# A change to a kernel

A Trainium2 kernel in raw Bass. Each change is traced through the code before it is run; then its result is given, and at the end why.

## The inputs

From the reference program:

~~~python
kernel_name = 'mk_vit_tower_cls_d1_tok_img1024_r4_ad4f4f'
~~~

The reference program's inputs, by name, type and shape:

~~~text
x: float32 [32, 64, 256, 4]
cls_tok: float32 [1, 1, 256]
L0_tok_Wq_w: float32 [64, 64]
L0_tok_Wq_b: float32 [64]
L0_tok_Wk_w: float32 [64, 64]
L0_tok_Wk_b: float32 [64]
L0_tok_Wv_w: float32 [64, 64]
L0_tok_Wv_b: float32 [64]
L0_tok_w_bias: float32 [256, 256]
L0_tok_out_w: float32 [256, 256]
L0_tok_out_b: float32 [256]
L0_tok_ln_g: float32 [256]
L0_tok_ln_b: float32 [256]
L0_tok_local_mask: bool [256, 256]
L0_attn_basis_q: float32 [32, 256]
L0_attn_phase_q: float32 [256, 32]
L0_attn_amp_q: float32 [256, 32]
L0_attn_basis_k: float32 [32, 256]
L0_attn_phase_k: float32 [256, 32]
L0_attn_amp_k: float32 [256, 32]
L0_attn_basis_v: float32 [32, 256]
L0_attn_phase_v: float32 [256, 32]
L0_attn_amp_v: float32 [256, 32]
L0_attn_basis_o: float32 [32, 256]
L0_attn_phase_o: float32 [256, 32]
L0_attn_amp_o: float32 [256, 32]
L0_ffn_w12: float32 [8, 512, 256]
L0_ffn_w3: float32 [8, 256, 256]
L0_ffn_shared_w1: float32 [1024, 256]
L0_ffn_shared_w2: float32 [1024, 256]
L0_ffn_shared_w3: float32 [256, 1024]
L0_ffn_router_w: float32 [8, 256]
L0_ffn_expert_bias: float32 [8]
~~~

## The kernel

This version passes the check below. Parts that the changes do not touch are left out, as marked.

~~~python
from contextlib import ExitStack
import numpy as np
import concourse.bass as bass
from concourse import mybir
F32 = mybir.dt.float32
F32R = mybir.dt.float32r
U8 = mybir.dt.uint8
ALU = mybir.AluOpType
ACT = mybir.ActivationFunctionType
AX_X = mybir.AxisListType.X
B, C, L, H = 32, 64, 256, 4
D = C * H
P = 128
LT = L // P
FT = D // P
NH, HD, HARM = 16, 16, 32
SLOT = 32
G = NH * SLOT // P
# ... lines 19 to 32 left out
TWO_PI_2 = float(np.float32(0.0019350051879882812))
TWO_PI_3 = float(2 * np.pi - TWO_PI_1 - TWO_PI_2)
ROUND = 12582912.0
def build(nc, a, out):
    with ExitStack() as whole:
        def sem(name):
            return whole.enter_context(nc.semaphore(name))
# ... lines 40 to 42 left out
        eye = whole.enter_context(nc.sbuf_tensor("eye", [P, P], F32))
        mhalf = whole.enter_context(nc.sbuf_tensor("mhalf", [P, 2], F32))
        ps = whole.enter_context(nc.psum_tensor("ps", [P, 8, 512], F32))
        with ExitStack() as ctx:
            stage_a(nc, ctx, sem, a, hscr, mv3, rs3, eye, mhalf, ps)
        with ExitStack() as ctx:
            stage_b(nc, ctx, sem, a, out, hscr, mv3, rs3, eye, ps)
def stage_a(nc, ctx, sem, a, hscr, mv3, rs3, eye, mhalf, ps):
    def sb(name, shape, dt=F32):
        return ctx.enter_context(nc.sbuf_tensor(name, shape, dt))
    pT = sb("pT", [P, NH, LT, N])
    spare = pT[:].rearrange("p h t l -> p (h t l)")
    at = [0]
    def temp(*shape):
        at[0] += int(np.prod(shape))
        assert at[0] <= NH * LT * N
        names = "abc"[:len(shape)]
        return spare[:, at[0] - int(np.prod(shape)):at[0]].rearrange(
            "p (%s) -> p %s" % (" ".join(names), " ".join(names)), **dict(zip(names, shape)))
    wbT, mskf = temp(LT, L), temp(LT, L)
# ... lines 63 to 72 stand in the diff
    lng = sb("lng", [P, LT * D])
    lnb = sb("lnb", [P, LT * D])
    basT = sb("basT", [P, FT, 3 * HARM])
    basoT = sb("basoT", [P, FT, HARM])
# ... lines 77 to 83 left out
    cls32 = sb("cls32", [P, D])
    clsst = sb("clsst", [1, 6])
    clsmv = sb("clsmv", [1, 2])
    clsrs = sb("clsrs", [1, 1])
# ... lines 88 to 93 stand in the diff
    h2 = sb("h2", [P, LT, D])
    rbc = sb("rbc", [3 * HARM, NH])
    ek = sb("ek", [P, LT, D])
    ekv = sb("ekv", [P, LT, D])
    tq = sb("tq", [P, FT, L])
    rden = sb("rden", [P, FT, L])
    y1 = sb("y1", [P, FT, L])
    yT = sb("yT", [P, FT, L])
# ... lines 102 to 114 left out
    khi = [sb("khi%d" % p, [P, FT, NP], F32R) for p in range(2)]
    klo = [sb("klo%d" % p, [P, FT, NP], F32R) for p in range(2)]
    q2 = [sb("q2_%d" % p, [P, G2, NP], F32R) for p in range(2)]
    km = [sb("km_%d" % p, [P, G2, 2, NP], F32R) for p in range(2)]
# ... lines 119 to 125 stand in the diff
    mx = sb("mx", [P, LT, NH])
    pc = [sb("pc%d" % p, [NH, N]) for p in range(2)]
    pcr = [sb("pcr%d" % p, [NH, N]) for p in range(2)]
    og = sb("og", [P, G, N])
    rc = sb("rc", [P, LT * NH])
    on = sb("on", [P, LT, D])
    onT = sb("onT", [P, FT, L])
    ro = sb("ro", [P, L])
    clso = sb("clso", [P, G, B])
    (c_load, c_set, d_step, half_ok, mask_ok, wb_ok, ew_ok, arg_ok, cos_ok, w_ok, clsvar_ok, clsrs_ok, clsz_ok, clsT_ps,
     clsT_ok, clsr_ps, clsr_ok, clsqkv_ps, spread_ok) = (
        sem(x) for x in ("c_load", "c_set", "d_step", "half_ok", "mask_ok", "wb_ok", "ew_ok", "arg_ok", "cos_ok", "w_ok",
# ... lines 138 to 143 stand in the diff
    p1, p2, hg_ok = sem("p1"), sem("p2"), sem("hg_ok")
    r_ps, r_ok, qk_ps, v_ps, v_ok, hi_ok, lo_ok, rep_ps, rep_ok, repd_ok = (
        sem(x) for x in ("r_ps", "r_ok", "qk_ps", "v_ps", "v_ok", "hi_ok", "lo_ok", "rep_ps", "rep_ok", "repd_ok"))
    negm_in = sem("negm_in")
    mx_ps, mx_ok, mt_ps, negm_ok = (sem(x) for x in ("mx_ps", "mx_ok", "mt_ps", "negm_ok"))
    pcr_ok, pc_ok = sem("pcr_ok"), sem("pc_ok")
# ... lines 150 to 164 stand in the diff
    MXN = SN + 2
    RN = 2 * G2
    LAG = 4
    U = 4
    VALUES_AT = (9, 12, 14)
    MX_AT = [3, 3, 3, 2, 3, 3, 3, 2, 2, 2, 2, 2, 2, 0, 0, 0]
    mx_upto = [sum(MX_AT[:n]) for n in range(NH + 1)]
# ... lines 172 to 197 stand in the diff
            if has(b + 1):
                sp.wait_ge(negm_ok, b + 2)
                for k in range(2):
# ... lines 201 to 226 stand in the diff
            pe.wait_ge(ekv_ok, 2 * j + 1 + n)
            for f in range(FT):
                for s in range(LT):
# ... lines 230 to 244 stand in the diff
            pe.wait_ge(z_ok, j + 1)
            for f in range(FT):
                for t in range(LT):
                    last = pe.transpose(ps[:, 2, f * L + t * P:f * L + (t + 1) * P], z[:, t, f * P:(f + 1) * P], eye[:])
# ... lines 249 to 254 left out
        def heads_qk(j, n):
            if n == 0:
                pe.wait_ge(r_ok, j + 1)
                if later(j):
# ... lines 259 to 268 left out
        def stack(j, p, r):
            g, kind = r // 2, r % 2
            pe.wait_ge(lo_ok, 2 * j + 1 + (r > 0))
            if r > 0 or later(j):
                pe.wait_ge(rep_ok, RN * j + r)
            if r > 1 or later(j):
# ... lines 275 to 280 left out
        def cls_tiles(m, p):
            if later(m):
# ... lines 283 to 300 left out
        def turn_maxima(m):
            pe.wait_ge(mx_ok, m * MXN + MXN)
            for t in range(LT):
                last = pe.transpose(ps[0:NH, 0, t * P:(t + 1) * P], mx[:, t, :], eye[:])
# ... lines 305 to 374 left out
        def step(b, p):
            for n in range(NH):
                todo = list(range(mx_upto[n], mx_upto[n + 1])) if has(b + 1) else []
                if todo:
                    maxima(b + 1, p + 1, todo[0])
                if has(b):
# ... lines 381 to 383 left out
                if has(b):
                    scores(b, p, 2 * n + 1)
                if n == 1 and has(b + 2):
                    turn(b + 2)
                if n == 2 and has(b + 2):
                    heads_qk(b + 2, 0)
                if n < LAG and has(b + 1):
                    stack(b + 1, p + 1, RN - LAG + n)
                if n > LAG and has(b + 2):
# ... lines 393 to 395 left out
                if has(b - 1):
# ... lines 397 to 406 left out
                if has(b) and n in VALUES_AT:
                    values(b, p, VALUES_AT.index(n))
                if has(b + 1):
                    if n == 1:
                        if has(b + 2):
# ... lines 412 to 415 left out
                if has(b + 2):
# ... lines 417 to 419 left out
                        heads_qk(b + 2, 1)
                    if n == LAG:
                        stack(b + 2, p + 2, 0)
                    if n == 15:
# ... lines 424 to 437 stand in the diff
        for g in range(G):
            last = pe.transpose(ps[0:B, 3, g * P:(g + 1) * P], clso[:, g, :], eye[:])
        last.then_inc(ot_ps, 1)
        pe.wait_ge(on_ok, LT * B + 1)
        for f in range(FT):
            last = pe.transpose(ps[:, 5, f * B:(f + 1) * B], on[0:B, 0, f * P:(f + 1) * P], eye[0:B, 0:B])
# ... lines 444 to 448 left out
        pe.wait_ge(ro_ok, B + 1)
        pe.wait_ge(h2_ok, B)
        pe.matmul(ps[0:B, 7, 0:D], ro[96:P, 0:B], W[96:P, :], start=True, stop=True).then_inc(o_ps, 1)
    @block.scalar
# ... lines 453 to 459 stand in the diff
            act.activation(ek[:, t, :].rearrange("p (h w) -> p h w", h=H), kv[:, :, 0:C], ACT.Exp).then_inc(ek_ok, 1)
        def turned(j):
            act.wait_ge(zt_ps, j + 1)
            act.activation(zT[:, :, 0:L], bank(2).rearrange("p (f l) -> p f l", f=FT), ACT.Copy).then_inc(zt_ok, 1)
# ... lines 464 to 472 left out
        def exps(b, n):
            act.wait_ge(s_ps, b * SN + n + 1)
            act.activation(pT[:, n // LT, n % LT, :], ps[:, 4 + n % 2, 0:N], ACT.Exp, scale=HD ** -0.5).then_inc(s_ok, 1)
# ... lines 476 to 480 left out
        def step(b, p):
            for n in range(NH):
                if has(b):
                    exps(b, 2 * n)
                    exps(b, 2 * n + 1)
                if n == 1 and has(b + 2):
                    turned(b + 2)
                if n == 2 and has(b + 2):
                    high(b + 2, p + 2, 0)
                if n < LAG and has(b + 1):
                    take_stack(b + 1, p + 1, RN - LAG + n)
                if n > LAG and has(b + 2):
                    take_stack(b + 2, p + 2, n - LAG)
                if has(b - 1):
                    if n == 0:
                        take_group(b - 1, G - 1)
                    if n == 3:
                        act.wait_ge(onT_ps, b)
                        act.activation(onT[:].rearrange("p f l -> p (f l)"), bank(7), ACT.Copy).then_inc(onT_ok, 1)
# ... lines 500 to 502 left out
                if has(b) and n in VALUES_AT:
                    take_group(b, VALUES_AT.index(n))
                if has(b + 1):
                    if n == 1:
                        act.wait_ge(v_ps, b + 2)
                        act.activation(va[(p + 1) % 2][:, :, :, 0:HD],
                                       bank(2).rearrange("p (t h d) -> p t h d", t=LT, h=NH), ACT.Copy).then_inc(v_ok, 1)
# ... lines 510 to 512 left out
                    if n == 15:
                        act.wait_ge(pcr_ok, b + 2)
                        act.activation(pc[(p + 1) % 2][:], pcr[(p + 1) % 2][:], ACT.Exp, scale=HD ** -0.5).then_inc(pc_ok, 1)
                if has(b + 2):
# ... lines 517 to 531 left out
        act.activation(ewT[:], wbT[:], ACT.Exp).then_inc(ew_ok, 1)
# ... lines 533 to 542 left out
    def _(dve):
        def mixer_ekv(j, t):
            dve.wait_ge(ek_ok, 2 * j + t + 1)
            kv = bank(3 - t).rearrange("p (h w) -> p h w", h=H)
            dve.tensor_tensor(ekv[:, t, :].rearrange("p (h w) -> p h w", h=H), kv[:, :, C:2 * C],
                              ek[:, t, :].rearrange("p (h w) -> p h w", h=H), ALU.mult).then_inc(ekv_ok, 1)
# ... lines 549 to 552 left out
        def mixer_y(j):
            dve.wait_ge(sum_ps, 2 * j + 2)
            dve.wait_ge(tq_ok, j + 1)
            flat = lambda t: t[:].rearrange("p f l -> p (f l)")
            dve.scalar_tensor_tensor(out=flat(y1), in0=flat(tq), scalar=1.0, in1=bank(2), op0=ALU.add,
                                     op1=ALU.mult).then_inc(y_step, 1)
            dve.wait_ge(y_step, 3 * j + 3)
            dve.scalar_tensor_tensor(out=flat(yT), in0=flat(y1), scalar=0.5, in1=flat(rden), op0=ALU.mult,
                                     op1=ALU.mult).then_inc(y_ok, 1)
        def mixer_stats(b):
            dve.wait_ge(h_ps, b + 1)
# ... lines 564 to 570 left out
            dve.tensor_scalar(rs[:], mv[:, :, 1], EPS, None, ALU.add).then_inc(ln1, 1)
        def mixer_norm(b):
            dve.wait_ge(p1, b + 1)
            for t in range(LT):
                dve.tensor_scalar(hn[:, t, :], ps[:, 3, t * D:(t + 1) * D], mv[:, t, 0:1], rs[:, t:t + 1],
                                  ALU.subtract, ALU.mult).then_inc(hn_ok, 1)
        def attn_stats(b, p):
            dve.wait_ge(h_st, b + 1)
            for t in range(LT):
                dve.bn_stats(st2[:, t, :], hres[p % U][:, t, :]).then_inc(ln2, 1)
# ... lines 581 to 585 left out
            dve.tensor_scalar(rs2[:], mv2[:, :, 1], EPS, None, ALU.add).then_inc(ln2, 1)
# ... lines 587 to 592 left out
        def low(j, p, n):
            dve.wait_ge(hi_ok, 2 * j + n + 1)
            hi, lo = ((qhi, qlo), (khi, klo))[n]
            dve.tensor_tensor(lo[p % 2][:, :, 0:N], ps[:, 2:4, 0:N], hi[p % 2][:, :, 0:N], ALU.subtract).then_inc(lo_ok, 1)
# ... lines 597 to 599 left out
        def cls_tiles(m, p):
            dve.wait_ge(mx_ps, m * MXN + 1)
            dve.tensor_reduce(negc[:], ps[0:NH, 0, 0:N], AX_X, ALU.max, negate=True).then_inc(negc_ok, 1)
            dve.wait_ge(negc_ok, m + 1)
# ... lines 604 to 612 left out
        def cls_shift(m, p):
            dve.wait_ge(negm_ok, m + 1)
            dve.tensor_tensor(pcr[p % 2][:], pcr[p % 2][:], negr[p % 2][0:NH, 0:N], ALU.add).then_inc(pcr_ok, 1)
        def normalise(b, t):
# ... lines 617 to 620 left out
            dve.tensor_tensor(on[:, t, :].rearrange("p (h d) -> p h d", d=HD), o[:, :, 0:HD],
                              rc[:, t * NH:(t + 1) * NH].rearrange("p (x o) -> p x o", o=1).broadcast_to([P, NH, HD]),
                              ALU.mult).then_inc(on_ok, 1)
            if t == LT - 1:
                dve.tensor_copy(clso[:, :, bass.ds(b, 1)], og[:, :, CLS:N]).then_inc(clso_ok, 1)
        def residual(b, p):
# ... lines 627 to 629 left out
            dve.tensor_tensor(flat(h2), bank(7), flat(hres[p % U]), ALU.add).then_inc(h2_ok, 1)
        def ffn_stats(b):
# ... lines 632 to 639 left out
            dve.tensor_copy(mv3[:, bass.ds(b * LT, LT), :].rearrange("p t m -> p (t m)"),
                            mvb[:].rearrange("p t m -> p (t m)")).then_inc(ln3, 1)
        def step(b, p):
            for n in range(NH):
                if has(b + 1):
                    for i in range(mx_upto[n], mx_upto[n + 1]):
                        maxima(b + 1, i)
                if has(b + 2) and n == 4:
                    low(b + 2, p + 2, 1)
                if n == 0 and has(b + 2):
                    attn_norm(b + 2, p + 2)
                if n < LAG and n % 2 == 1 and has(b + 1):
                    take_stack(b + 1, p + 1, RN - LAG + n)
                if n > LAG and n % 2 == 1 and has(b + 2):
                    take_stack(b + 2, p + 2, n - LAG)
                if has(b - 1):
# ... lines 656 to 661 left out
                if has(b + 1) and n == 14:
                    cls_shift(b + 1, p + 1)
                if has(b + 2) and n == 2:
                    low(b + 2, p + 2, 0)
                if has(b + 2) and n == 15:
                    cls_tiles(b + 2, p + 2)
                if has(b + 3):
# ... lines 669 to 677 left out
                        mixer_norm(b + 3)
                    if n == 14:
                        attn_stats(b + 3, p + 3)
        dve.memset(h2[:], 0.0)
# ... lines 682 to 690 stand in the diff
            dve.memset(t[:].bitcast(F32), 0.0)
        dve.memset(mv3[:, B * LT:, :], 0.0)
        dve.memset(vbd[:], 0.0)
        dve.memset(va[0][:], 0.0)
# ... lines 695 to 703 left out
        def chain(ins):
            steps[0] += 1
            ins.then_inc(d_step, 1)
            dve.wait_ge(d_step, steps[0])
        dve.tensor_copy(mskf[:], mskT[:]).then_inc(mask_ok, 1)
        chain(dve.tensor_scalar(tn[:], phs[:], 1.0 / (2 * np.pi), ROUND, ALU.mult, ALU.add))
        chain(dve.tensor_scalar(tr[:], tn[:], ROUND, None, ALU.subtract))
        chain(dve.scalar_tensor_tensor(out=tn[:], in0=tr[:], scalar=-TWO_PI_1, in1=phs[:], op0=ALU.mult, op1=ALU.add))
        chain(dve.scalar_tensor_tensor(out=W[:], in0=tr[:], scalar=-TWO_PI_2, in1=tn[:], op0=ALU.mult, op1=ALU.add))
        chain(dve.scalar_tensor_tensor(out=tn[:], in0=tr[:], scalar=-TWO_PI_3, in1=W[:], op0=ALU.mult, op1=ALU.add))
        chain(dve.scalar_tensor_tensor(out=W[:], in0=tn[:], scalar=-1.0, in1=tn[:], op0=ALU.mult, op1=ALU.max))
        dve.tensor_scalar(tn[:], W[:], -1.0, float(np.pi / 2), ALU.mult, ALU.add).then_inc(arg_ok, 1)
        chain(dve.bn_stats(clsst[:], clsr[:]))
        chain(dve.bn_aggr(clsmv[:], clsst[:]))
        dve.tensor_scalar(clsrs[:], clsmv[:, 1:2], EPS, None, ALU.add).then_inc(clsvar_ok, 1)
        dve.wait_ge(clsrs_ok, 1)
        dve.tensor_scalar(clsz[:], clsr[:], clsmv[:, 0:1], clsrs[:], ALU.subtract, ALU.mult).then_inc(clsz_ok, 1)
        dve.wait_ge(cos_ok, 1)
        chain(dve.tensor_tensor(W[:], tr[:], amp[:], ALU.mult))
        for n in range(3):
            last = dve.tensor_copy(Wz[n * HARM:(n + 1) * HARM, n, :], W[n * HARM:(n + 1) * HARM, :])
# ... lines 725 to 730 stand in the diff
        for n in range(2):
            for f in range(FT):
                last = dve.tensor_scalar(bdf[:, n, f, :], bdm[:, f, :], ps[:, 4, n * FT + f:n * FT + f + 1], None, ALU.mult)
        chain(last)
        chain(dve.tensor_copy(bdh[:], bdf[:]))
        dve.tensor_tensor(bdl[:].rearrange("p a f h -> p (a f h)"), bdf[:].rearrange("p a f h -> p (a f h)"),
                          bdh[:].rearrange("p a f h -> p (a f h)"), ALU.subtract)
        dve.tensor_copy(vbd[:, :, HD], eye[0:NH, 0:NH])
        dve.tensor_tensor(vbd[:, :, 0:HD], ps[0:NH, 3, 0:D].rearrange("p (h d) -> p h d", d=HD),
                          vbdm[:].rearrange("p (h d) -> p h d", d=HD), ALU.mult).then_inc(spread_ok, 1)
        steps_of(dve, step)
        dve.wait_ge(ot_ps, LT * B + 1)
        o = ps[0:B, 3, :].rearrange("p (h s) -> p h s", s=SLOT)
        dve.reciprocal(rc[0:B, 0:NH], o[:, :, HD]).then_inc(rc_ok, 1)
        dve.wait_ge(rc_ok, LT * B + 1)
        dve.tensor_tensor(on[0:B, 0, :].rearrange("p (h d) -> p h d", d=HD), o[:, :, 0:HD],
                          rc[0:B, 0:NH].rearrange("p (x o) -> p x o", o=1).broadcast_to([B, NH, HD]),
                          ALU.mult).then_inc(on_ok, 1)
# ... lines 749 to 752 left out
        dve.tensor_tensor(h2[0:B, 0, :], ps[0:B, 7, 0:D], cls32[0:B, :], ALU.add).then_inc(h2_ok, 1)
        dve.wait_ge(h2_ok, B + 1)
        dve.bn_stats(st3[:, 0, :], h2[:, 0, :]).then_inc(ln3, 1)
        dve.wait_ge(ln3, 5 * B + 1)
        dve.bn_aggr(mv3[:, B * LT, :], st3[:, 0, :]).then_inc(ln3, 1)
        dve.wait_ge(ln3, 5 * B + 2)
        dve.tensor_scalar(rs3[:], mv3[:, :, 1], EPS, None, ALU.add).then_inc(ln3, 1)
# ... lines 760 to 765 stand in the diff
            pool.wait_ge(hn_ok, b * 2 + 2)
            pool.tensor_tensor(flat(hn), flat(hn), lng[:], ALU.mult).then_inc(hg_ok, 1)
            pool.wait_ge(hg_ok, b + 1)
            if not isinstance(b, int) or b >= U:
                pool.wait_ge(h2_ok, b - U + 1)
            pool.tensor_tensor(flat(hres[p % U]), flat(hn), lnb[:], ALU.add).then_inc(h_st, 1)
            pool.wait_ge(ln2, b * 5 + 5)
            pool.tensor_tensor(rs2[:], rs2[:], mhalf[:], ALU.pow).then_inc(p2, 1)
        pool.wait_ge(mask_ok, 1)
        pool.wait_ge(c_load, LOADED)
        pool.tensor_tensor(wbT[:], wbT[:], mskf[:], ALU.mult).then_inc(wb_ok, 1)
# ... lines 777 to 787 stand in the diff
    def sb(name, shape, dt=F32):
        return ctx.enter_context(nc.sbuf_tensor(name, shape, dt))
    I32 = mybir.dt.int32
    K = B + 1
    TOP = 2
    REG = K * L + P
    NT = (TOP * K * L + NE * (P - 1)) // P + 1
# ... lines 795 to 805 left out
    before = sb("before", [P, ONE, NE])
    earlierf = sb("earlierf", [P, P])
    earlier = sb("earlier", [P, P], F32R)
# ... lines 809 to 838 left out
    two = sb("two", [P, LT, TOP])
# ... lines 840 to 849 left out
    rows = sb("rows", [1, NT], I32)
# ... lines 851 to 858 left out
    tq = sb("list_tq", [1, NT])
    mark = sb("mark", [P, 1])
    w_hi, w_lo, b_load, r_hi, r_lo = (sem(x) for x in ("w_hi", "w_lo", "b_load", "r_hi", "r_lo"))
    w_in = [sem("w_in0"), sem("w_in1")]
    hb_in, z3_ok, zt3_ps, zhi_ok, zlo_ok, lg_ps, th_ok, gt_step, gate_ok, pos_ps, rt_step, idx_ok, base_ok, kept = (
        sem(x) for x in ("hb_in", "z3_ok", "zt3_ps", "zhi_ok", "zlo_ok", "lg_ps", "th_ok", "gt_step", "gate_ok",
                         "pos_ps", "rt_step", "idx_ok", "base_ok", "kept"))
    zs_out = [sem("zs_out%d" % p) for p in range(3)]
    seen, tail_ok = sem("seen"), sem("tail_ok")
    tail_out, tab_step, tab_ok = sem("tail_out"), sem("tab_step"), sem("tab_ok")
# ... lines 869 to 871 left out
    def later(k):
        return not isinstance(k, int) or k > 0
# ... lines 874 to 880 left out
    with nc.Block() as block:
        @block.sync
        def _(sp):
# ... lines 884 to 894 left out
            with sp.Fori(NU + 2, K) as k:
                sp.wait_ge(z3_ok, k)
                sp.dma_start(hb[0][:], hscr[bass.ds(k, 1)].rearrange("n p t d -> p (n t) d")).then_inc(hb_in, 16)
# ... lines 898 to 953 left out
        def _(act):
            def prepare(k):
# ... lines 956 to 960 left out
                act.activation(th[:], ps[:, 1, 0:ONE], ACT.Tanh, scale=0.5).then_inc(th_ok, 1)
# ... lines 962 to 972 left out
        def _(dve):
            def scores(k):
                dve.wait_ge(th_ok, k + 1)
                dve.tensor_scalar(sc[:], th[:], 0.5, 0.5, ALU.mult, ALU.add).then_inc(gt_step, 1)
                dve.wait_ge(gt_step, k * GS + 1)
                dve.tensor_tensor(key[:], sc[:], ebias[:], ALU.add).then_inc(gt_step, 1)
# ... lines 979 to 988 left out
                dve.tensor_tensor(f(eq), f(eq), f(before), ALU.mult).then_inc(gt_step, 1)
                dve.wait_ge(gt_step, k * GS + 4)
                dve.tensor_tensor(f(gt), f(gt), f(eq), ALU.add).then_inc(gt_step, 1)
                dve.wait_ge(gt_step, k * GS + 5)
                dve.tensor_reduce(rank[:], gt[:], AX_X, ALU.add).then_inc(gt_step, 1)
# ... lines 994 to 997 left out
            def places(k, p, n):
                dve.wait_ge(pos_ps, k + 1)
                dve.tensor_tensor(slot[:], ps[:, 2, 0:ONE], filled[:], ALU.add).then_inc(rt_step, 1)
                dve.wait_ge(rt_step, k * RS + 1)
                dve.tensor_tensor(filled[:].rearrange("p (t e) -> p t e", t=LT),
                                  ps[:, 2, ONE:ONE + NE].rearrange("p (o e) -> p o e", o=1).broadcast_to([P, LT, NE]),
                                  filled[:].rearrange("p (t e) -> p t e", t=LT), ALU.add).then_inc(base_ok, 1)
                dve.tensor_tensor(slot[:], slot[:], mask[:].bitcast(F32), ALU.mult).then_inc(rt_step, 1)
# ... lines 1006 to 1008 left out
                dve.tensor_reduce(ssum[:], by_t(slot[:]), AX_X, ALU.add).then_inc(rt_step, 1)
                dve.wait_ge(rt_step, k * RS + 3)
                dve.tensor_copy(two[:, :, 0], smax[:])
                dve.tensor_tensor(two[:, :, 1], ssum[:], smax[:], ALU.subtract).then_inc(rt_step, 1)
# ... lines 1013 to 1021 left out
                dve.tensor_scalar(idx[p][:], two[:].rearrange("p t c -> p (t c)"), 1.0, None,
                                  ALU.subtract).then_inc(idx_ok, 1)
# ... lines 1024 to 1028 left out
                dve.tensor_copy(slots[:, bass.ds(k * LT * TOP, LT * TOP)], idx[p][:]).then_inc(kept, 1)
# ... lines 1030 to 1034 left out
                dve.tensor_copy(gates[:, bass.ds(k * LT * TOP, LT * TOP)], gnow[:]).then_inc(kept, 1)
            def low(k):
                dve.wait_ge(zhi_ok, k + 1)
                dve.tensor_tensor(zlo[0][:].rearrange("p f l -> p (f l)"), ps[:, 0, :],
                                  zhi[0][:].rearrange("p f l -> p (f l)"), ALU.subtract).then_inc(zlo_ok, 1)
# ... lines 1040 to 1051 left out
            dve.tensor_tensor(rwl[:].rearrange("p f e -> p (f e)"), rwr[:], rwh[:].rearrange("p f e -> p (f e)"),
                              ALU.subtract).then_inc(r_lo, 1)
# ... lines 1054 to 1062 left out
            def chain(ins):
                n[0] += 1
                ins.then_inc(tab_step, 1)
                dve.wait_ge(tab_step, n[0])
# ... lines 1067 to 1113 left out
        def _(pool):
            def step(k, p, n):
                if first(k, NU):
                    pool.wait_ge(w_hi, k + 1)
                    pool.tensor_tensor(wlo[:, k, :], raw[k % RAW], whi[:, k, :], ALU.subtract).then_inc(w_lo, 1)
                pool.wait_ge(idx_ok, k + 1)
                pool.tensor_tensor(mark[:], rowid[:], rowid[:], ALU.add).then_inc(seen, 1)
# ... lines 1121 to 1133 left out
    z_in, y_out = [sem("z_in0"), sem("z_in1")], [sem("y_out0"), sem("y_out1")]
    xt_ps, xhi_ok, xlo_ok, x12_ps, xs_ok, xu_ok, xh_ps, xhh_ok, xhl_ok, xy_ps, xy_ok = (
        sem(x) for x in ("xt_ps", "xhi_ok", "xlo_ok", "x12_ps", "xs_ok", "xu_ok", "xh_ps", "xhh_ok", "xhl_ok",
                         "xy_ps", "xy_ok"))
    with nc.Block() as block:
# ... lines 1139 to 1153 left out
        def _(sp):
            def load(i, p):
                row = sp.value_load(rows[0:1, bass.ds(i, 1)], min_val=0, max_val=NE * REG - P)
                sp.dma_start(zin(p), zs[bass.ds(row, P), :]).then_inc(z_in[p % 2], 16)
            def step(i, p):
# ... lines 1159 to 1161 left out
                if valid(i - 2):
                    sp.wait_ge(xy_ok, i - 1)
                    sp.dma_start(ys[bass.ds((i - 2) * P, P), :], ysb(p)).then_inc(y_out[p % 2], 16)
# ... lines 1165 to 1255 left out
        def _(dve):
            def step(i, p):
                q = (p + 1) % 2
                if valid(i + 1):
                    dve.wait_ge(xhi_ok, i + 2)
                    dve.tensor_tensor(zlo[q][:, 0, :], ps[:, q, 0:D], zhi[q][:, 0, :], ALU.subtract).then_inc(xlo_ok, 1)
                if valid(i - 1):
                    dve.wait_ge(xhh_ok, i)
                    dve.tensor_tensor(hlo[:, q, 0:UH], ps[:, 4 + q, 0:UH], hhi[:, q, 0:UH],
                                      ALU.subtract).then_inc(xhl_ok, 1)
                if valid(i):
# ... lines 1267 to 1269 left out
                    dve.tensor_tensor(xu(p), ps[:, 2 + p, UH:2 * UH], xsil(p), ALU.mult).then_inc(xu_ok, 1)
            tiles(dve, step)
    hb3_in = [sem("hb3_in0"), sem("hb3_in1")]
    z_ok3, t3_ps, hi3_ok, lo3_ok, hid_ps, sil_ok, uu_ok, hhi_ok, hlo_ok, out_ps, acc_ok, out_d = (
        sem(x) for x in ("z_ok3", "t3_ps", "hi3_ok", "lo3_ok", "hid_ps", "sil_ok", "uu_ok", "hhi_ok", "hlo_ok",
                         "out_ps", "acc_ok", "out_d"))
    idx3_ok, y_in, seen3 = sem("idx3_ok"), sem("y_in"), sem("seen3")
    AN = 1 + TOP
    yg = raw2[:, 0:LT * TOP * D].rearrange("p (t c d) -> p t c d", t=LT, c=TOP)
    with nc.Block() as block:
# ... lines 1280 to 1287 left out
        def _(sp):
            def step(k, p):
                if not isinstance(k, int) or k < K - 2:
                    sp.wait_ge(acc_ok, k * AN + 1)
                    sp.dma_start(hb[p][:], hscr[bass.ds(k + 2, 1)].rearrange("n p t d -> p (n t) d")).then_inc(hb3_in[p], 16)
# ... lines 1293 to 1378 left out
        def _(dve):
            def z_low(k, p):
                dve.wait_ge(hi3_ok, k + 1)
                dve.tensor_tensor(zlo[p][:].rearrange("p f l -> p (f l)"), ps[:, 6, :],
                                  zhi[p][:].rearrange("p f l -> p (f l)"), ALU.subtract).then_inc(lo3_ok, 1)
            def product(k, u):
                dve.wait_ge(sil_ok, k * NS + u + 1)
                dve.tensor_tensor(uu[:, u % 2, :].rearrange("p (c l) -> p c l", c=2),
                                  ps[:, 2 * (u % 2):2 * (u % 2) + 2, L:2 * L],
                                  sil[:, u % 2, :].rearrange("p (c l) -> p c l", c=2), ALU.mult).then_inc(uu_ok, 1)
            def split(k, u):
                dve.wait_ge(hhi_ok, k * NS + u + 1)
                dve.tensor_tensor(hlo[:, u % 2, :], uu[:, u % 2, :], hhi[:, u % 2, :], ALU.subtract).then_inc(hlo_ok, 1)
            def pick(k):
                if later(k):
                    dve.wait_ge(y_in, 64 * k)
                    dve.wait_ge(seen3, k)
                dve.tensor_copy(idx[0][:], idxs[:, bass.ds(k * LT * TOP, LT * TOP)]).then_inc(idx3_ok, 1)
            def gather(k, p):
                dve.wait_ge(out_ps, k * NS + NS)
                fl = lambda t: t[:].rearrange("p t d -> p (t d)")
                if later(k):
                    dve.wait_ge(out_d, 16 * k)
                dve.tensor_copy(gnow[:], gates[:, bass.ds(k * LT * TOP, LT * TOP)])
                dve.tensor_tensor(fl(acc), ps[:, 4, :], fl(hb[p]), ALU.add).then_inc(acc_ok, 1)
                dve.wait_ge(y_in, 64 * k + 64)
                for c in range(TOP):
                    dve.wait_ge(acc_ok, k * AN + c + 1)
                    for t in range(LT):
                        last = dve.scalar_tensor_tensor(out=acc[:, t, :], in0=yg[:, t, c, :],
                                                        scalar=gnow[:, c * LT + t:c * LT + t + 1], in1=acc[:, t, :],
                                                        op0=ALU.mult, op1=ALU.add)
                    last.then_inc(acc_ok, 1)
            def blk(k, p):
                nxt = not isinstance(k, int) or k < K - 1
                for u in range(NS):
                    product(k, u)
                    split(k, u)
                    if u == 0 and later(k):
# ... lines 1418 to 1431 left out
        def _(pool):
            with pool.Fori(0, K) as k:
                pool.wait_ge(idx3_ok, k + 1)
                pool.tensor_tensor(mark[:], rowid[:], rowid[:], ALU.add).then_inc(seen3, 1)
                for t in range(LT):
                    for c in range(TOP):
                        at = t * TOP + c
                        pool.indirect_dma_start(yg[:, t, c, :], None, ys,
                                                bass.IndirectOffsetOnAxis(idx[0][:, at:at + 1], 0)).then_inc(y_in, 16)
def layout(i):
    f = lambda x: np.ascontiguousarray(x)
    z = lambda *s: np.zeros(s, np.float32)
# ... lines 1444 to 1455 stand in the diff
    o["lng"] = f(np.tile(t["tok_ln_g"][None], (P, LT)))
    o["lnb"] = f(np.tile(t["tok_ln_b"][None], (P, LT)))
    o["basT"] = tiles(np.concatenate([t["attn_basis_" + n].T for n in "qkv"], axis=1))
    o["basoT"] = tiles(t["attn_basis_o"].T)
    for name, src in (("phs", "phase"), ("amp", "amp")):
        o[name] = f(np.concatenate([t[f"attn_{src}_{n}"].T for n in "qkvo"]))
    heads = np.arange(NH)
    sel = z(P, 4, 4, P)
    for kind, places in enumerate(((0, 1), (2,), (0, 2), (1,))):
        for g in range(4):
            for j in range(2):
                for place in places:
                    to = SLOT2 * j + HD * place
                    sel[(2 * g + j) * HD:(2 * g + j + 1) * HD, kind, g, to:to + HD] = np.eye(HD)
    o["sel"] = sel
    col = np.arange(P)
    o["bdm"] = f((col[None, None] == HPF * np.arange(FT)[None, :, None] + col[:, None, None] // HD).astype(np.float32))
    o["vbdm"] = f((np.arange(D)[None] // HD == heads[:, None]).astype(np.float32))
    o["eye"] = np.eye(P, dtype=np.float32)
    cls = np.asarray(i["cls_tok"]).reshape(1, D)
    o["clsr"] = f(cls)
    o["cls32"] = f(np.tile(cls, (P, 1)))
    sw = [np.asarray(t["ffn_shared_w%d" % n]) for n in (1, 2, 3)]
    wu = z(NU, P, FT * 2 * UH + 2 * D)
    for u in range(NU):
        if u < NS:
            r = slice(u * UH, (u + 1) * UH)
            w_in, w_out = np.concatenate([sw[0][r], sw[1][r]]), sw[2][:, r]
        else:
            w_in, w_out = t["ffn_w12"][u - NS], t["ffn_w3"][u - NS]
        wu[u, :, :FT * 2 * UH] = tiles(w_in.T).reshape(P, -1)
        wu[u, :, FT * 2 * UH:] = tiles(w_out.T).reshape(P, -1)
    o["wu"] = wu
    o["routerT"] = tiles(t["ffn_router_w"].T).reshape(P, -1)
    o["ebias"] = f(np.tile(t["ffn_expert_bias"][None], (P, LT)))
    e = np.arange(NE)
    o["before"] = f(np.tile((e[None] < e[:, None]).astype(np.float32)[None], (P, LT, 1)))
    slots = (B + 1) * L + P
    o["earlier"] = f((np.arange(P)[:, None] < np.arange(P)[None]).astype(np.float32))
    o["region"] = f(np.tile((e * slots + 1).astype(np.float32)[None], (P, LT)))
    o["rowid"] = f(np.arange(P, dtype=np.float32)[:, None])
    o["tileid"] = f(np.arange((2 * (B + 1) * L + NE * (P - 1)) // P + 1, dtype=np.float32)[None])
    return o
def kernel(**inputs):
# ... lines 1500 to 1505 left out
    aps = {k[3:]: nc.dram_tensor(k, v.shape, _mybir.dt.from_np(v.dtype), kind="ExternalInput").ap()
# ... lines 1507 to 1511 left out
~~~

## The check

Each version is built for the chip and then run in the instruction-level simulator with its race detector on. The run must end, and the outputs must be finite and agree with the reference within bounds. A version can fail by a data race, a semaphore race, a deadlock, NaN or inf, wrong values, a read of memory that it has not written, or a refusal by the build. The simulator fills memory that was never written with NaN and refuses most reads of bytes that still belong to an earlier tile.

## Change 1, to the kernel above

~~~diff
--- before.py
+++ after.py
@@ -63,10 +63,17 @@
     phs, amp, tr, tn = temp(D), temp(D), temp(D), temp(D)
     selw = temp(4, 4, P)
     bdf = temp(2, FT, P)
+    wkv, wq, idn = temp(2, 2 * C), temp(2, 2, P), temp(C)
+    brow = temp(H * 2 * C + D)
+    bq = temp(1)
     xs = sb("xs", [P, L * H])
-    wkv = sb("wkv", [P, 2 * C])
-    wq = sb("wq", [P, C])
-    idn = sb("idn", [P, D])
+    xh = [sb("xh%d" % p, [P, H, L], F32R) for p in range(2)]
+    wkvr = sb("wkvr", [P, 2, 2 * C], F32R)
+    wqr = sb("wqr", [P, 2, 2, P], F32R)
+    idr = sb("idr", [P, C], F32R)
+    browr = sb("browr", [2 * SLOT, H * 2 * C + D], F32R)
+    oner = sb("oner", [2 * SLOT, P], F32R)
+    bqh = sb("bqh", [P, 1])
     mskT = sb("mskT", [P, LT, L], U8)
     ewT = sb("ewT", [P, LT, L])
     outw = sb("outw", [P, FT, D])
@@ -88,6 +95,7 @@
     clsz = sb("clsz", [1, D])
     one1 = sb("one1", [1, 1])
     tick = sb("tick", [P, 1])
+    ptick = sb("ptick", [P, 2])
     mvb = sb("mvb", [P, LT, 2])
     mh65 = sb("mh65", [P, (B + 1) * LT])
     hres = [sb("hres%d" % p, [P, LT, D]) for p in range(4)]
@@ -119,7 +127,7 @@
     bdh = sb("bdh", [P, 2, FT, P], F32R)
     bdl = sb("bdl", [P, 2, FT, P], F32R)
     negr = [sb("negr%d" % p, [P, NP], F32R) for p in range(2)]
-    negc_ok, x_rows = sem("negc_ok"), sem("x_rows")
+    negc_ok = sem("negc_ok")
     negc = sb("negc", [NH, 1])
     vbd = sb("vbd", [NH, NH, SLOT])
     va = [sb("va%d" % p, [P, LT, NH, SLOT]) for p in range(2)]
@@ -138,6 +146,7 @@
                          "clsvar_ok", "clsrs_ok", "clsz_ok", "clsT_ps", "clsT_ok", "clsr_ps", "clsr_ok", "clsqkv_ps",
                          "spread_ok"))
     x_in, h2_out = sem("x_in"), sem("h2_out")
+    xround_ok, xsp_ok, mixw_ok = sem("xround_ok"), sem("xsp_ok"), sem("mixw_ok")
     q_ps, kv_ps, ek_ok, tq_ok, ekv_ok, sum_ps = (sem(x) for x in ("q_ps", "kv_ps", "ek_ok", "tq_ok", "ekv_ok", "sum_ps"))
     y_step, y_ok, h_ps, ln1, hn_ok, h_st, ln2, z_ok, zt_ps, zt_ok = (
         sem(x) for x in ("y_step", "y_ok", "h_ps", "ln1", "hn_ok", "h_st", "ln2", "z_ok", "zt_ps", "zt_ok"))
@@ -150,15 +159,13 @@
     s_ps, s_ok, pv_ps, og_ok, ot_ps, rc_ok, on_ok, onT_ps, onT_ok, ro_ps, ro_ok, o_ps, h2_ok, ln3, clso_ok = (
         sem(x) for x in ("s_ps", "s_ok", "pv_ps", "og_ok", "ot_ps", "rc_ok", "on_ok", "onT_ps", "onT_ok",
                          "ro_ps", "ro_ok", "o_ps", "h2_ok", "ln3", "clso_ok"))
-    loads = [(wkv, a["wkv"]), (wq, a["wq"]), (idn, a["idn"]), (wbT, a["wbT"]), (mskT, a["mskT"]),
+    loads = [(wkv, a["wkv"]), (wq, a["wq"]), (idn, a["idn"]), (brow, a["brow"]), (bq, a["bq"]), (wbT, a["wbT"]), (mskT, a["mskT"]),
              (outw, a["outw"]), (lng, a["lng"]), (lnb, a["lnb"]), (basT, a["basT"]), (basoT, a["basoT"]),
              (phs, a["phs"]), (amp, a["amp"]), (selw, a["sel"]), (bdm, a["bdm"]),
              (vbdm, a["vbdm"]), (eye, a["eye"]), (clsr, a["clsr"]), (cls32, a["cls32"])]
     LOADED = 16 * len(loads)
     def bank(n, w=512):
         return ps[:, n, 0:w]
-    def xcol(t, h):
-        return xs[:, h:L * H:H] if t is None else xs[:, t * P * H + h:(t + 1) * P * H:H]
     def later(i):
         return not isinstance(i, int) or i > 0
     SN = LT * NH
@@ -172,26 +179,31 @@
     assert mx_upto[NH] == SN
     def has(i):
         return not isinstance(i, int) or 0 <= i < B
-    def steps_of(eng, step):
+    def steps_of(eng, step, rounds=B // U - 1):
         for b in range(-3, 1):
             step(b, b % U)
-        with eng.Fori(0, (B - U) // U) as i:
+        with eng.Fori(0, rounds) as i:
             for p in range(1, U + 1):
                 step(U * i + p, p % U)
-        for b in range(B - 3, B + 1):
+        for b in range(U * rounds + 1, B + 1):
             step(b, b % U)
     block = ctx.enter_context(nc.Block())
     @block.sync
     def _(sp):
         for dst, src in loads:
             sp.dma_start(dst[:], src).then_inc(c_load, 16)
+        for k in range(2):
+            sp.dma_start(xs[k * C:(k + 1) * C, :],
+                         a["x"][0:1].rearrange("n c l h -> (n c) (l h)")).then_inc(x_in, 16)
         sp.wait_ge(half_ok, 1)
         sp.dma_start(hscr[B], h2[:]).then_inc(h2_out, 16)
         def step(b, p):
-            if has(b + 3):
-                if later(b + 3):
-                    sp.wait_ge(h_ps, b + 3)
-                sp.dma_start(xs[0:C, :], a["x"][bass.ds(b + 3, 1)].rearrange("n c l h -> (n c) (l h)")).then_inc(x_in, 16)
+            if has(b + 4):
+                if later(b + 4):
+                    sp.wait_ge(xsp_ok, b + 4)
+                for k in range(2):
+                    sp.dma_start(xs[k * C:(k + 1) * C, :],
+                                 a["x"][bass.ds(b + 4, 1)].rearrange("n c l h -> (n c) (l h)")).then_inc(x_in, 16)
             if has(b - 1):
                 sp.wait_ge(h2_ok, b)
                 sp.dma_start(hscr[bass.ds(b - 1, 1)].rearrange("n p t d -> p (n t) d"), h2[:]).then_inc(h2_out, 16)
@@ -201,26 +213,31 @@
                     row = SLOT2 * k + STACKED
                     sp.dma_start(q2[(p + 1) % 2][row:row + 1, :, :].bitcast(F32),
                                  negr[(p + 1) % 2][k:NH:2, :].bitcast(F32)).then_inc(negm_in, 16)
-        steps_of(sp, step)
+        steps_of(sp, step, B // U - 2)
         sp.wait_ge(h2_ok, B + 1)
         sp.dma_start(hscr[B], h2[:]).then_inc(h2_out, 16)
         sp.wait_ge(h2_out, 16 * (B + 2))
     @block.tensor
     def _(pe):
-        def mixer_q(j):
-            pe.wait_ge(x_in, j * 16 + 16)
+        def mixer_q(j, p):
+            pe.wait_ge(xsp_ok, j + 1)
             if later(j):
                 pe.wait_ge(lo_ok, 2 * j)
             for f in range(FT):
                 for hh in range(2):
-                    last = pe.matmul(ps[hh * C:(hh + 1) * C, 2, f * L:(f + 1) * L], wq[:], xcol(None, 2 * f + hh),
-                                     start=True, stop=True)
+                    for term in range(2):
+                        last = pe.matmul(ps[:, 2, f * L:(f + 1) * L], wqr[:, term, hh, :], xh[p % 2][:, 2 * f + hh, :],
+                                         start=(hh == 0 and term == 0), stop=(hh == 1 and term == 1))
             last.then_inc(q_ps, 1)
-        def mixer_kv(j, t):
+        def mixer_kv(j, p, t):
             if t == 1:
                 pe.wait_ge(tq_ok, j + 1)
+            pe.matmul(ps[:, 3 - t, :], oner[:], browr[:, 0:H * 2 * C], start=True, stop=False, skip_group_check=True)
             for h in range(H):
-                last = pe.matmul(ps[:, 3 - t, h * 2 * C:(h + 1) * 2 * C], xcol(t, h), wkv[:], start=True, stop=True)
+                for term in range(2):
+                    last = pe.matmul(ps[:, 3 - t, h * 2 * C:(h + 1) * 2 * C], xh[p % 2][:, h, t * P:(t + 1) * P],
+                                     wkvr[:, term, :], start=False, stop=(h == H - 1 and term == 1),
+                                     skip_group_check=True)
             last.then_inc(kv_ps, 1)
         def mixer_sum(j, n):
             pe.wait_ge(ek_ok, 2 * j + 2)
@@ -230,15 +247,17 @@
                     last = pe.matmul(ps[:, 3 - n, f * L:(f + 1) * L], (ek, ekv)[n][:, s, f * P:(f + 1) * P],
                                      ewT[:, s, :], start=(s == 0), stop=(s == LT - 1))
             last.then_inc(sum_ps, 1)
-        def mixer_out(j, t):
+        def mixer_out(j, p, t):
             if t == 0:
                 pe.wait_ge(y_ok, j + 1)
             o = ps[:, 3, t * D:(t + 1) * D]
+            pe.matmul(o, oner[:], browr[:, H * 2 * C:], start=True, stop=False, skip_group_check=True)
+            for h in range(H):
+                pe.matmul(o[:, h * C:(h + 1) * C], xh[p % 2][:, h, t * P:(t + 1) * P], idr[:], start=False, stop=False,
+                          skip_group_check=True)
             for f in range(FT):
-                pe.matmul(o, yT[:, f, t * P:(t + 1) * P], outw[:, f, :], start=(f == 0), stop=False)
-            for h in range(H):
-                last = pe.matmul(o[:, h * C:(h + 1) * C], xcol(t, h), idn[:, h * C:(h + 1) * C],
-                                 start=False, stop=(h == H - 1))
+                last = pe.matmul(o, yT[:, f, t * P:(t + 1) * P], outw[:, f, :], start=False, stop=(f == FT - 1),
+                                 skip_group_check=True)
             if t == LT - 1:
                 last.then_inc(h_ps, 1)
         def turn(j):
@@ -424,14 +443,15 @@
                         cls_tiles(b + 2, p + 2)
                 if has(b + 3):
                     if n == 4:
-                        mixer_q(b + 3)
+                        mixer_q(b + 3, p + 3)
                     if n in (5, 6):
-                        mixer_kv(b + 3, n - 5)
+                        mixer_kv(b + 3, p + 3, n - 5)
                     if n in (7, 8):
                         mixer_sum(b + 3, n - 7)
                     if n in (10, 11):
-                        mixer_out(b + 3, n - 10)
+                        mixer_out(b + 3, p + 3, n - 10)
         pe.wait_ge(ew_ok, 1)
+        pe.wait_ge(mixw_ok, 1)
         pe.wait_ge(spread_ok, 1)
         steps_of(pe, step)
         pe.wait_ge(clso_ok, B + 1)
@@ -453,7 +473,7 @@
     def _(act):
         def mixer_gate(j):
             act.wait_ge(q_ps, j + 1)
-            act.activation(tq[:].rearrange("p f l -> p (f l)"), bank(2), ACT.Tanh, scale=0.5).then_inc(tq_ok, 1)
+            act.activation(tq[:].rearrange("p f l -> p (f l)"), bank(2), ACT.Tanh, bias=bqh[:], scale=0.5).then_inc(tq_ok, 1)
         def mixer_exp(j, t):
             act.wait_ge(kv_ps, 2 * j + t + 1)
             kv = bank(3 - t).rearrange("p (h w) -> p h w", h=H)
@@ -682,9 +702,7 @@
         dve.memset(mh65[:], -0.5)
         dve.memset(mhalf[:], -0.5).then_inc(half_ok, 1)
         dve.memset(clso[:], 0.0).then_inc(clso_ok, 1)
-        dve.memset(xs[C:P, :], 0.0).then_inc(x_rows, 1)
-        dve.wait_ge(x_rows, 1)
-        dve.memset(xs[C:C + 1, :], 1.0)
+        dve.memset(oner[:].bitcast(F32), 1.0)
         dve.memset(Wz[:], 0.0)
         dve.memset(one1[:], 1.0)
         for t in (*qhi, *qlo, *khi, *klo, *q2, *km, *negr):
@@ -725,6 +743,15 @@
         last.then_inc(w_ok, 1)
         dve.tensor_copy(sel[:], selw[:])
         dve.tensor_copy(eyer[:], eye[:])
+        dve.tensor_copy(wkvr[:], wkv[:])
+        dve.tensor_copy(wqr[:], wq[:])
+        dve.tensor_copy(idr[:], idn[:])
+        dve.tensor_scalar(bqh[:], bq[:], 0.5, None, ALU.mult)
+        chain(dve.tensor_copy(browr[:], brow[0:2 * SLOT, :]))
+        dve.tensor_tensor(wkvr[:, 1, :], wkv[:, 1, :], wkvr[:, 1, :], ALU.subtract)
+        dve.tensor_tensor(wqr[:, 1, :, :], wq[:, 1, :, :], wqr[:, 1, :, :], ALU.subtract)
+        dve.tensor_tensor(browr[SLOT:2 * SLOT, :], brow[SLOT:2 * SLOT, :], browr[SLOT:2 * SLOT, :],
+                          ALU.subtract).then_inc(mixw_ok, 1)
         dve.wait_ge(clsr_ok, 1)
         dve.tensor_copy(rbc[:], rT[:, CLS:N].broadcast_to([3 * HARM, NH])).then_inc(clsr_ok, 1)
         dve.wait_ge(clsqkv_ps, 1)
@@ -760,6 +787,17 @@
     @block.gpsimd
     def _(pool):
         flat = lambda t: t[:].rearrange("p t d -> p (t d)")
+        def split_x(j, p):
+            pool.wait_ge(x_in, 32 * j + 32)
+            if later(j - 1):
+                pool.wait_ge(h_ps, j - 1)
+            pool.tensor_tensor(ptick[:], mhalf[:], mhalf[:], ALU.add)
+            rows = xs[:].rearrange("p (l h) -> p h l", h=H)
+            pool.tensor_copy(xh[p % 2][:], rows).then_inc(xround_ok, 1)
+            pool.wait_ge(xround_ok, j + 1)
+            pool.tensor_tensor(xh[p % 2][C:P, :, :], rows[C:P, :, :], xh[p % 2][C:P, :, :],
+                               ALU.subtract).then_inc(xsp_ok, 1)
+            pool.wait_ge(xsp_ok, j + 1)
         def mixer_affine(b, p):
             pool.wait_ge(ln1, b * 5 + 5)
             pool.tensor_tensor(rs[:], rs[:], mhalf[:], ALU.pow).then_inc(p1, 1)
@@ -777,11 +815,18 @@
         pool.wait_ge(half_ok, 1)
         pool.wait_ge(clsvar_ok, 1)
         pool.tensor_tensor(clsrs[:], clsrs[:], mhalf[0:1, 0:1], ALU.pow).then_inc(clsrs_ok, 1)
+        split_x(0, 0)
         for b in range(U):
+            split_x(b + 1, b + 1)
             mixer_affine(b, b)
-        with pool.Fori(0, B // U - 1) as i:
+        with pool.Fori(0, B // U - 2) as i:
             for p in range(U):
+                split_x(U * i + U + p + 1, p + 1)
                 mixer_affine(U * i + U + p, p)
+        for b in range(B - U, B):
+            if has(b + 1):
+                split_x(b + 1, b + 1)
+            mixer_affine(b, b % U)
         pool.wait_ge(ln3, 5 * B + 3)
         pool.tensor_tensor(rs3[:], rs3[:], mh65[:], ALU.pow)
 def stage_b(nc, ctx, sem, a, out, hscr, mv3, rs3, eye, ps):
@@ -1444,12 +1489,19 @@
     t = {k[3:]: np.asarray(v) for k, v in i.items() if k.startswith("L0_")}
     o = {"x": f(i["x"])}
     tiles = lambda m: f(m.reshape(-1, P, m.shape[1]).transpose(1, 0, 2))
-    wkv = z(P, 2 * C)
-    wkv[:C, :C], wkv[:C, C:] = t["tok_Wk_w"].T, t["tok_Wv_w"].T
-    wkv[C, :C], wkv[C, C:] = t["tok_Wk_b"], t["tok_Wv_b"]
-    o["wkv"] = wkv
-    o["wq"] = f(np.concatenate([t["tok_Wq_w"].T, t["tok_Wq_b"][None], z(P - C - 1, C)]))
-    o["idn"] = f(np.concatenate([np.tile(np.eye(C, dtype=np.float32), (1, H)), t["tok_out_b"][None], z(P - C - 1, D)]))
+    wkv, wq = z(P, 2, 2 * C), z(P, 2, 2, P)
+    both = np.concatenate([t["tok_Wk_w"].T, t["tok_Wv_w"].T], axis=1)
+    for term, copies in ((0, 2), (1, 1)):
+        for k in range(copies):
+            wkv[k * C:(k + 1) * C, term] = both
+            for hh in range(2):
+                wq[k * C:(k + 1) * C, term, hh, hh * C:(hh + 1) * C] = t["tok_Wq_w"].T
+    o["wkv"], o["wq"] = wkv, wq
+    o["idn"] = f(np.tile(np.eye(C, dtype=np.float32), (2, 1)))
+    brow = z(P, H * 2 * C + D)
+    brow[0:2 * SLOT:SLOT] = np.concatenate([np.tile(np.concatenate([t["tok_Wk_b"], t["tok_Wv_b"]]), H), t["tok_out_b"]])
+    o["brow"] = brow
+    o["bq"] = f(np.tile(t["tok_Wq_b"], 2)[:, None])
     o["wbT"] = tiles(t["tok_w_bias"].T)
     o["mskT"] = tiles(t["tok_local_mask"].T)
     o["outw"] = tiles(t["tok_out_w"])
~~~

### Trace

**Step 1. The hunks in order.**
- Temps: `wkv`, `wq`, `idn` move into `spare` (over `pT`), joined by `brow` and `bq`. New SBUF: `xh` x2, `wkvr`, `wqr`, `idr`, `browr`, `oner`, `bqh`, `ptick`.
- Semaphores: `x_rows` goes; `xround_ok`, `xsp_ok`, `mixw_ok` come. `loads` grows by two and `xcol` goes.
- `steps_of` gains `rounds`; sync loads x into both halves of `xs`, one batch further ahead.
- Tensor: `mixer_q`, `mixer_kv`, `mixer_out` use F32R operands in banks 2 and 3, and there is a wait on `mixw_ok`.
- Scalar: `mixer_gate` takes `bias=bqh[:]`.
- Vector: the memset of `xs` is replaced by one of `oner`; the weights are split.
- Pool: `split_x` is added and the loop is peeled.
- `layout`: new arrays.

**Step 2. Does `spare` hold the temps?** Elements: wbT+mskf 1024, four D temps 1024, selw 2048, bdf 512, wkv 256, wq 512, idn 64, brow 512+256=768, bq 1. The sum is 6209. `pT` has 16·2·N with N above 256, so at least 8192. The assert holds.

**Step 3. Are temps overwritten before their readers finish?** `pT` is first written by `exps`, after `s_ps`, from tensor work behind `pe.wait_ge(mixw_ok, 1)` and `spread_ok`. `mixw_ok` sits on the last vector split, after every read of wkv, wq, idn, bq and brow. The VectorE queue is strict FIFO, as the Trainium skill's PSUM page states, and the increment fires on completion. Closed by those waits. The vector wait on `c_load` is in left-out lines; the pool one uses `LOADED`, computed from `len(loads)`.

**Step 4. Weight splits.** `wkvr` and `wqr` are rounded; `chain(dve.tensor_copy(browr...))` waits on `d_step` before the in-place subtractions read them. Term 0 of the host arrays fills rows 0:64 and 64:128, term 1 rows 0:64 only. After the split, term 0 is w_hi in both halves; term 1 is w_lo above zeros. With xh = (x_hi; x_lo) the two matmuls give (x_hi+x_lo)·w_hi + x_hi·w_lo. The dropped product is low times low.

Bias: brow rows 0 and 32 carry it, browr row 32 becomes the remainder, and `oner` is 64 rows of ones. The result is hi+lo once, over K=64. `wqr[:, 1, :, :]` has two free dims; the four-dim copy has the form of the `bdh` copy.

**Step 5. `mixer_q`.** For f=0 the order is (hh,term) = 00, 01, 10, 11, and start is only on 00. `wqr[:, term, hh, :]` is zero outside columns hh·64..+63, so adding hh=1 leaves the lower half unchanged. The f=1 start clears bank 2's bits, but f=0 has finished and its data stay. The gate computes tanh(0.5·q + bqh), with bqh = 0.5·b tiled twice over 128 partitions: correct. `bqh` reaches ScalarE through `q_ps`, behind `mixw_ok`.

**Step 6. `mixer_kv` and `mixer_out`.** The bias matmul writes all 512 columns with start, setting every bit; eight matmuls then add 128-column blocks. Column order k then v per head matches `np.tile(...)` with H. In `mixer_out`, the bias starts 256 columns, four identity matmuls add x_hi+x_lo through the stacked `idr`, and two fp32 matmuls add the output term. At t=1 the start clears t=0's bits after t=0 is complete. The wait on `y_ok` precedes the first write to bank 3. Does an early start hit a live group? Each group is consecutive on the tensor queue, so no.

**Step 7. `split_x` data.** `xs` column l·4+h viewed as `p h l` is [P,4,256]; `xh` has that shape. The copy raises `xround_ok`; pool waits j+1, then subtracts on rows 64:128, same partitions in and out. The skill's GPSIMD page warns that consecutive Pool instructions are no barrier between cores. The wait supplies one here, and each core touches its own partitions anyway. Mixed F32/F32R subtraction on pool also occurs for `wlo`. `ptick` reads `mhalf` after `half_ok`.

**Step 8. `xs` and `x_in`.** Two loads for j=0 give 32. Sync step b=-3 loads j=1 after `xsp_ok` >= 1, hence after split 0 consumed 32. Split j waits 32j+32, the full total, with no later batch in flight. Rows 64:128 are now DMA-written, so removing the memset leaves nothing unwritten.

**Step 9. `xh` reuse.** Split j=2 waits `h_ps` >= 1: mixer 0's last matmul is done. Split 3 waits 2. Splits 0 and 1 need none. Tensor waits `xsp_ok` >= j+1. In the loop b and p have equal parity, so `(p+3)%2` and pool's `(p+1)%2` pick buffer j%2; at b=-3, p=1 gives buffer 0.

**Step 10. Trip counts.** Sync: rounds=6, b=1..24 loads j=5..28; the tail 25..32 loads 29..31, with `has` ending it. With 7 rounds, b=28 would touch batch 32; that is avoided. Other engines: 7 rounds, b=1..28, tail 29..32. Pool: splits 0, 1..4, then i=0..5 splits 5..28 and affines 4..27, then affines 28..31 with splits 29..31. Every batch appears once.

**Step 11. Deadlock?** Split b+3 stands behind affine b+1, whose statistics come in vector step b-2 and whose `h2_ok` >= b-2 comes in the same step. Its load is in sync step b-1, behind sync step b-2's `negm_ok` >= b. Mixer b+3 runs in tensor step b, later than all of these. Affine b+3, needed in step b, follows split b+4. That needs `h_ps` >= b+3 (step b-1) and the load at the head of sync step b, behind `negm_ok` >= b+1 (step b-1). No cycle. At the start, split 1 needs only split 0 and its load.

**Step 12. Space.** Added bytes: xh 8192, wkvr 1024, wqr 2048, idr 256, browr 3072, oner 512, plus 12 small. Removed: 512+256+1024 = 1792. Net growth is about 13.0 KiB. Several buffers are in left-out lines, so the total cannot be formed. The visible ones make a large sum, so space stays an open risk with no printed line showing an overflow.

**Step 13. Weighing.** Riskiest new access: pool's rewrite of `xh` beneath tensor reads, closed by `pool.wait_ge(h_ps, j - 1)`. Of the removed waits, the old `x_in` and `h_ps` gates are replaced by `xsp_ok`; `x_rows` goes with the memsets of `xs` that it ordered, and `mixw_ok` is new, for the split weights. No fault follows from the printed lines; the forecast is a pass, with SBUF space as the remaining doubt.

Verdict before the run: it passes the check (chance of passing: 80 in 100).

### Result

The version passed the check. It also gave the right result on a Trainium2 chip.

## Why change 1 passed

A near version failed with a data race:

~~~text
RaceCondition: Serialization hazard (Pool instruction with Q7 core 0 reading SBUF partitions 64-79 then Pool instruction with Q7 core 4 reading SBUF partitions 64-79): the earlier instruction is Pool instruction #13 and engine Pool is only synchronized with Pool instructions through #12 when the current instruction issues; two Q7 cores both reading, or both writing, the same 16 SBUF partitions at the same time can corrupt data and hang the Pool engine (seen on trn2 hardware). Make the Pool engine wait for the earlier instruction's completion before it issues the current one.
Earlier instruction:
[cut]
~~~

From that version to this one:

~~~diff
--- before.py
+++ after.py
@@ -798,4 +798,5 @@
             pool.tensor_tensor(xh[p % 2][C:P, :, :], rows[C:P, :, :], xh[p % 2][C:P, :, :],
                                ALU.subtract).then_inc(xsp_ok, 1)
+            pool.wait_ge(xsp_ok, j + 1)
         def mixer_affine(b, p):
             pool.wait_ge(ln1, b * 5 + 5)
~~~

The subtract in `split_x` is the weak place. Its operands are `rows[C:P, :, :]` and `xh[p % 2][C:P, :, :]`, so they start at partition 64. Q7 cores are counted from the operand's start, so core 0 serves partitions 64-79. The pool instructions around it start at 0, where core 4 serves 64-79.

The near version lacks only the closing `pool.wait_ge(xsp_ok, j + 1)`. Its message has core 0 reading 64-79, then core 4 reading 64-79, with Pool synchronized only through #12 while the earlier instruction is #13. The pair is not named. It is likely the subtract of `split_x(1, 1)` followed by the `rs` power of `mixer_affine(0, 0)`, which reads `rs` and `mhalf` from partition 0. The semaphore wait between them is `ln1`, which follows from the mixer of batch 0 and says nothing about that subtract. The subtract of `split_x(0, 0)` is covered even without the added wait: the sync engine issues the loads of batch 1 only after `xsp_ok` reaches 1, and `split_x(1, 1)` waits for those loads through `x_in`.

The rule comes from the message: two Q7 cores both reading, or both writing, the same 16 partitions at once can corrupt data and hang Pool, so Pool must wait for the earlier instruction. The added wait does this after the subtract. Before it, `pool.wait_ge(xround_ok, j + 1)` separates the copy, where core 4 serves 64-79, from the subtract. Both sides of the shifted instruction are therefore closed. The chip run gave the right result.

The trace in hindsight. The forecast was right. The deciding risk was only half closed: step 7 credits the `xround_ok` wait before the subtract, but no step uses the `xsp_ok` wait after it, and the last step names the rewrite of `xh` as riskiest. Step 7 is false in "each core touches its own partitions anyway": the subtract starts at 64, so core 0 serves 64-79, which core 4 serves in the copy. The recounts hold: 6209 elements in `spare`, 15116 bytes added, 1792 removed. Step 3 rested partly on a left-out vector `c_load` wait, and step 12 on unprinted buffers. The result settles the space doubt.

To carry over. When a Pool compute instruction is added whose operands start at a partition other than 0, map its Q7 cores from that start and check for a completion wait both before it and before the next Pool instruction on the same partitions, even when both only read.
